# A change to a kernel

A Trainium2 kernel in raw Bass. Each change is traced through the code before it is run; then its result is given, and at the end why.

## The inputs

From the reference program:

~~~python
kernel_name = 'mk_macaron_d1_jaxref_r4_a1d12e'
_drawn_inputs = setup_inputs
def setup_inputs(seed: int=0):
    np.random.seed(seed)
    _w = jnp.asarray
    def _L0_attn_setup():
        import jax, jax.numpy as jnp
        import numpy as np
        D_MODEL = 512
        key = jax.random.key(seed)
        kx, kw, kb = jax.random.split(key, 3)
        B, T, D = (4, 1024, D_MODEL)
        x = jax.random.normal(kx, (B, T, D), dtype=jnp.float32)
        scale = 1.0 / np.sqrt(D)
        W = jax.random.uniform(kw, (D, 3 * D), dtype=jnp.float32, minval=-scale, maxval=scale)
        b = jax.random.uniform(kb, (3 * D,), dtype=jnp.float32, minval=-scale, maxval=scale)
        return {'x': x, 'W': W, 'b': b}
    _L0_attn_in = _L0_attn_setup()
    def _L0_ffn_setup():
        import jax, jax.numpy as jnp
        import numpy as np
        EPS = 1e-06
        Q_B = 128.0
        def layer_norm(x):
            mean = jnp.mean(x, axis=-1, keepdims=True)
            var = jnp.var(x, axis=-1, keepdims=True)
            return (x - mean) / jnp.sqrt(var + EPS)
        def absmax_quant(x):
            gamma = jnp.max(jnp.abs(x), axis=-1, keepdims=True)
            x_hat = jnp.clip(x * Q_B / gamma, -Q_B + EPS, Q_B - EPS)
            return x_hat * gamma / Q_B
        def ternarize_weights(w):
            gamma = jnp.mean(jnp.abs(w))
            return jnp.sign(jnp.round(w / (gamma + EPS))) * gamma
        def bitlinear(x, w):
            xn = layer_norm(x)
            x_hat = xn + jax.lax.stop_gradient(absmax_quant(xn) - xn)
            w_hat = w + jax.lax.stop_gradient(ternarize_weights(w) - w)
            return jnp.einsum('bsd,od->bso', x_hat, w_hat)
        key = jax.random.key(seed)
        k1, k2, k3 = jax.random.split(key, 3)
        B, S, D = (4, 512, 512)
        x = jax.random.normal(k1, (B, S, D), dtype=jnp.float32)
        w_fc = jax.random.normal(k2, (4 * D, D), dtype=jnp.float32) / np.sqrt(D)
        w_proj = jax.random.normal(k3, (D, 4 * D), dtype=jnp.float32) / np.sqrt(4 * D)
        return {'x': x, 'w_fc': w_fc, 'w_proj': w_proj}
    _L0_ffn_in = _L0_ffn_setup()
    _d = {'L0_attn_x': _L0_attn_in['x'], 'L0_attn_W': _L0_attn_in['W'], 'L0_attn_b': _L0_attn_in['b'], 'L0_ffn_w_fc': _L0_ffn_in['w_fc'], 'L0_ffn_w_proj': _L0_ffn_in['w_proj']}
    _x0 = _d['L0_attn_x']
    _d['L0_attn_x'] = jax.random.normal(jax.random.fold_in(jax.random.key(seed), 1), (2, 2048, 512), dtype=_x0.dtype)
    del _x0
    return _d
def setup_inputs(seed=0):
    import zlib
    import numpy as np
    out = dict(_drawn_inputs(seed))
    spreads = {}
    factors = {'L0_attn_b': 8.0}
    for name, (base, spread) in spreads.items():
        noise = np.random.default_rng([zlib.crc32(name.encode()), seed]).standard_normal(out[name].shape)
        drawn = base * np.exp(spread * noise) if base else spread * noise
        out[name] = jnp.asarray(drawn.astype(out[name].dtype))
    for name, factor in factors.items():
        out[name] = (out[name] * factor).astype(out[name].dtype)
    return out
~~~

## The kernel

This version passes the check below. Parts that the changes do not touch are left out, as marked.

~~~python
from contextlib import ExitStack
import concourse.bass as bass
from concourse import mybir
F32 = mybir.dt.float32
F16 = mybir.dt.float16
F8 = mybir.dt.float8e4
ALU = mybir.AluOpType
ACT = mybir.ActivationFunctionType
AX = mybir.AxisListType
P = 128
EPS_LN = 1e-5
EPS_BIT = 1e-6
XS = 2048.0
XF = 1024.0
US = 1024.0
GS = 2.0 ** -5
TS = GS * US
MU = 256.0
def wait(eng, sem, value):
    if isinstance(value, int) and value <= 0:
        return
    eng.wait_ge(sem, value)
def macaron_kernel(nc, x, WT, W, b, wfT, wpT, out):
    NB, T, D = x.shape
    F = wfT.shape[1]
    DC = D // P
    FB = F // P
    SUB = 4
    TOK = SUB * P
    NT = NB * T // TOK
    TPB = T // TOK
    LAG = 4
    STEPS = 16
    G_RING, P_RING, T_RING = 3, 4, 5
    HD = D // 2
    NS = NT * SUB
# ... lines 37 to 43 left out
    with ExitStack() as ctx:
# ... lines 45 to 48 left out
        X = sb("X", [P, NS, D])
# ... lines 50 to 52 left out
        qT = sb("qT", [P, 2 * DC, TOK], F16)
# ... lines 54 to 56 left out
        Gacc = sb("Gacc", [P, DC, D])
# ... lines 58 to 71 left out
        hlA = region(2048, 2056, F16).rearrange("p (h s d) -> p h s d", h=2, s=SUB)
        hlQ = region(4104, 2048, F16).rearrange("p (s h d) -> p h s d", h=2, s=SUB)
        hlQ_rows = region(4104, 2048, F16).rearrange("p (s k) -> p s k", s=SUB)
        fv = region(6152, 1792)
        vb = region(6152, 1024).rearrange("p (r t) -> p r t", r=2)
        ub = region(7944, 1024).rearrange("p (r t) -> p r t", r=2)
# ... lines 78 to 81 left out
        PIECE = ((0, 512, 0), (512, 512, 8), (1024, 768, 16))
        def row_half(k):
            return fv[:, HD * k:HD * (k + 1)]
        def hl_part(i, h):
            at, w, _ = PIECE[i]
            return hl[:, 2 * at + h * w:2 * at + (h + 1) * w]
        def xT_block(K, k, h, c):
            i = min(k // 2, 2)
            return xT[:, K % 2, PIECE[i][2] + h * PIECE[i][1] // P + 2 * (k - 2 * i) + c, :]
# ... lines 91 to 93 left out
        def wf_quarter(j):
            return wf[:, j // 2, 0:4].rearrange("p (h q) c d -> p q h c d", q=2)[:, j % 2]
# ... lines 96 to 102 stand in the diff
        diag = [[r.rearrange("p (c d) -> p c d", c=DC) for r in (mu_row[o], GD32[o])] for o in (0, 1)]
        low16 = SB[:].rearrange("p j d -> p (j d)").bitcast(F16).rearrange("p (s d) -> p s d", d=D)
        wf_st = X[:, 4 * SUB:8 * SUB, :].rearrange("p (c s) d -> p c (s d)", c=DC)
        wp_st = [X[:, 2 * SUB:4 * SUB, :], region(2048, 4096).rearrange("p (c d) -> p c d", d=D)]
        WT_st = X[:, 6 * SUB:8 * SUB, :]
# ... lines 108 to 118 left out
        rA, nbA = small("rA", NS), small("nbA", NS)
# ... lines 120 to 134 left out
        k1, q1, k2, q2, kk, qq, kv, prod, ip, scol, bsc, sc2 = (
# ... lines 136 to 140 left out
        A = [bank("A0"), bank("A1")]
        S = [bank("S0"), bank("S1")]
# ... lines 143 to 159 left out
        tern_f, tern_p = sem("tern_f"), sem("tern_p")
        tsum_ready, tsum_saved = sem("tsum_ready"), sem("tsum_saved")
        u_chain, u_scale, u_hi, u_lo = (sem(n) for n in ("u_chain", "u_scale", "u_hi", "u_lo"))
        U_landed = [sem(f"U_landed{r}") for r in range(4)]
        ln_stat, ln_aggr, ln_pre, ln_pow, ln_r, ln_v, ln_hi, ln_lo = (
# ... lines 165 to 169 left out
        x_summed, blocks_made = sem("x_summed"), sem("weight_blocks_made")
# ... lines 171 to 184 left out
        post_step, post_pre, post_pow, x_pre, x_sub = (
            sem(n) for n in ("post_step", "post_pre", "post_pow", "x_pre", "x_sub"))
# ... lines 187 to 196 left out
        thr_p, sc_chain, sc_one = sem("thr_p"), sem("sc_chain"), sem("sc_one")
        POST = 9
# ... lines 199 to 206 stand in the diff
                if 0 <= r < 2 * STEPS:
                    return o, r
# ... lines 209 to 214 left out
        def wait_turned_g(eng, Q):
            wait(eng, gT_landed[Q % T_RING], 16 * (Q // T_RING + 1))
        block = ctx.enter_context(nc.Block())
        @block.sync
        def _(sp):
            def turn_x(K, i):
                at, w, block = PIECE[i]
                sp.wait_ge(ln_lo["F"], SUB + 3 * K + i + 1)
                wait(sp, p4_done, 2 * K - 2)
                sp.dma_start(xT[:, K % 2, block:block + 2 * w // P, :], hl[:, 2 * at:2 * (at + w)], transpose=True
                             ).then_inc(xT_landed[i], 16)
# ... lines 226 to 230 left out
            def turn_U(i):
                sp.wait_ge(u_lo, i + 1)
                sp.dma_start(U[:, i // 4, :, :, (i % 4) * P:(i % 4 + 1) * P].rearrange("p h c t -> p (h c) t"),
                             ut_rows[:, i % 4, :], transpose=True).then_inc(U_landed[i % 4], 16)
            def turn_g(Q):
                sp.wait_ge(lo_done, Q + 1)
                wait(sp, proj_done, Q - T_RING + 1)
                sp.dma_start(GT[:, Q % T_RING], GP[:, Q % P_RING, :], transpose=True
                             ).then_inc(gT_landed[Q % T_RING], 16)
            def store(u):
                r = u - NS
                sp.wait_ge(x_sub, u + 1)
                sp.dma_start(out_v[:, r, :], X[:, r, :]).then_inc(out_stored, 16)
            for i in range(SUB):
                sp.dma_start(X[:, i, :], x_v[:, i, :]).then_inc(s_x0[i], 16)
# ... lines 246 to 250 left out
            for n in range(2 * NT):
                if n == NT - 1:
# ... lines 253 to 273 stand in the diff
            store(2 * NS - 1)
            sp.wait_ge(out_stored, 16 * NS)
        @block.gpsimd
        def _(pool):
# ... lines 278 to 293 left out
            def load_WT(c):
                if c == 0:
                    pool.wait_ge(tern_f, 7)
                pool.dma_start(WT_st[:, 2 * c:2 * c + 2, :], WT_v[:, 2 * c:2 * c + 2, :]).then_inc(s_WT, 16)
            def ln_pow_F(k):
                part = f_part(k)
                rsqrt(pw[:, part], ve[:, part], ln_pre["F"], ln_pow["F"], k)
            def sum_rows(K):
                tt = nc.gpsimd.tensor_tensor
                pool.wait_ge(ln_v["F"], SUB + 2 * K + 2)
                pool.wait_ge(ln_lo["F"], SUB + 3 * K)
                tt(row_half(S1), row_half(S3), row_half(A22), ALU.add).then_inc(x_summed, 1)
                pool.wait_ge(x_summed, 4 * K + 1)
                tt(row_half(S3), row_half(A11), row_half(S3), ALU.subtract).then_inc(x_summed, 1)
                tt(row_half(S2), row_half(S1), row_half(A11), ALU.subtract).then_inc(x_summed, 1)
                pool.wait_ge(x_summed, 4 * K + 3)
                tt(row_half(S4), row_half(A12), row_half(S2), ALU.subtract).then_inc(x_summed, 1)
# ... lines 311 to 331 stand in the diff
                    for h in range(2):
# ... lines 333 to 335 left out
                    last.then_inc(gd_ready, 1)
# ... lines 337 to 362 stand in the diff
                if r == STEPS:
                    rsqrt(ip[:], prod[:], red_chain, s_pow, o, RC)
                if nxt:
                    ln_pow_F(2 * n + 2)
                if n == 1:
# ... lines 368 to 376 stand in the diff
            ln_pow_F(0)
            pool.wait_ge(s_wp[3], 16)
            load_x(2)
# ... lines 380 to 394 stand in the diff
        @block.tensor
        def _(pe):
            def fc0(s):
                i, j = sub_quarter(0, s)
                wait(pe, gelu_done, s - 1)
                pe.wait_ge(x0_saved, i + 1)
                for c in range(DC):
                    pe.wait_ge(tern_f, c + 1 if j == 0 else DC + j)
# ... lines 403 to 407 left out
            def product(G, dst, rows, block, start, done):
                for c in range(2):
                    for h in range(2):
                        last = nc.tensor.matmul(dst[:], xT_block(G // 2, rows, h, c), wf[:, G % 2, block, c, :],
# ... lines 412 to 414 left out
            def fc(n, s):
                G, t = SUB * (n - 1) + s // 4, s % 4
# ... lines 417 to 423 stand in the diff
                    pe.wait_ge(gelu_done, STEPS - 1 if G == 0 else STEPS + 4 * (G - 1) + 1)
# ... lines 425 to 427 left out
                    else:
                        pe.wait_ge(gelu_done, STEPS + 4 * (G - 1) + 2)
# ... lines 430 to 441 left out
            def proj(n, s):
                i, j = sub_quarter(n, s)
                Q = STEPS * n + s
# ... lines 445 to 514 left out
            def quad(o, r):
                if r in (4, 6):
                    h = (r - 4) // 2
                    pe.wait_ge((g_hi, g_lo)[h], DC * (o + 1))
                    if h == 0:
                        pe.wait_ge(x_sub, SUB)
                        wait(pe, qd, QN * o)
# ... lines 522 to 525 left out
                    for i in range(DC - 1):
                        for j in range(i + 1, DC):
                            last = nc.tensor.transpose(ps[:, k * P:(k + 1) * P], GH[o][:, h, i, j * P:(j + 1) * P],
# ... lines 529 to 535 stand in the diff
                    for j in range(2):
                        for b in range(DC):
                            for c in range(DC):
                                for h in range(2):
                                    last = nc.tensor.matmul(SQ[:, 8 * j + 2 * b:8 * j + 2 * b + 2],
# ... lines 541 to 547 stand in the diff
                        last = nc.tensor.matmul(SQ[:, c * P:(c + 1) * P], ones32[:], diag[o][0][:, c, :],
                                                start=True, stop=True)
                    last.then_inc(mrow_ready, 1)
                if r in Q_STEP:
                    k = Q_STEP.index(r)
# ... lines 553 to 619 left out
        def _(act):
            def row0(s):
                buf = vb if s < 2 else ub
                act.wait_ge(ln_r["F"], 4)
                nc.scalar.activation(buf[:, s % 2, :], X[:, s, :], ACT.Identity, bias=nbF[:, s:s + 1],
                                     scale=rf[:, s:s + 1]).then_inc(ln_v["F"], 1)
                act.wait_ge(ln_v["F"], s + 1)
                nc.scalar.activation(hl0[:, 0, s, 0:D], buf[:, s % 2, :], ACT.Copy).then_inc(ln_hi["F"], 1)
# ... lines 628 to 633 stand in the diff
                nc.scalar.activation(ub[:, s % 2, :], X[:, at, :], ACT.Identity, bias=nbA[:, at:at + 1],
                                     scale=rA[:, at:at + 1]).then_inc(ln_v["Q"], 1)
                act.wait_ge(ln_v["Q"], SUB * k + s + 1)
                nc.scalar.activation(hlQ[:, 0, s, 0:D], ub[:, s % 2, :], ACT.Copy).then_inc(ln_hi["Q"], 1)
            def high_A(k, s):
# ... lines 639 to 645 stand in the diff
                    act.wait_ge(ln_v["F"], SUB + 2 * K + 1)
                else:
                    act.wait_ge(x_summed, 4 * K + 2 * i)
                wait(act, xT_landed[i], 16 * K)
                nc.scalar.activation(hl_part(i, 0), fv[:, at:at + w], ACT.Copy).then_inc(ln_hi["F"], 1)
            def copy_p1(G):
                act.wait_ge(p1_done, G + 1)
                nc.scalar.activation(H[(G + 1) % 2][:], H[G % 2][:], ACT.Copy).then_inc(p1_copied, 1)
            def save_p5(G):
                act.wait_ge(p5_done, G + 1)
                wait(act, c22_made, G)
                nc.scalar.activation(E5[:], HG[:], ACT.Copy).then_inc(p5_saved, 1)
            def gelu(n, s):
                i, j = sub_quarter(n, s)
                Q = STEPS * n + s
# ... lines 661 to 671 left out
            def high(n, s):
                Q = STEPS * n + s
# ... lines 674 to 678 left out
            def square(n, s):
                i, j = sub_quarter(n, s)
                Q = STEPS * n + s
                wait(act, sq_done, Q)
                nc.scalar.activation(dump, gf[:, Q % G_RING, :], ACT.Square, saturate=False,
                                     accum_out=g_sq[:, n % 2, i, j:j + 1]).then_inc(sq_done, 1)
            def quad(o, r):
                if 0 <= r < DC:
                    if r == 0:
                        act.wait_ge(gram_saved, DC * TPB * (o + 1))
                    nc.scalar.activation(GH[o][:, 0, r, r * P:D], Gacc[:, r, r * P:D], ACT.Copy).then_inc(g_hi, 1)
                if r == 5:
                    act.wait_ge(gt_ready, 2 * o + 1)
                    k = 0
                    for i in range(DC - 1):
                        w = DC - 1 - i
                        last = nc.scalar.activation(
                            GH[o][:, 0, i + 1:DC, i * P:(i + 1) * P],
# ... lines 697 to 716 stand in the diff
                    high(0, s)
                    square(0, s)
                    hooks(s)
                    rows(0, s, False, False, True)
            def tile(n, with_gram, with_q, nxt, hooks=None):
                for s in range(STEPS):
                    G, t = SUB * (n - 1) + s // 4, s % 4
                    if t == 0:
                        copy_p1(G)
# ... lines 726 to 733 stand in the diff
                        square(n, s - 1)
# ... lines 735 to 737 left out
                            high(n, q)
# ... lines 739 to 745 stand in the diff
                        hooks(s)
# ... lines 747 to 750 left out
            def abs_sum(src, dst, view=turned):
                wait(act, abs_act, sums_done[0])
                nc.scalar.activation(view, src, ACT.Abs, accum_out=dst).then_inc(abs_act, 1)
# ... lines 754 to 765 left out
            for i in range(SUB):
                act.wait_ge(x0_turned, i + 1)
                nc.scalar.activation(xT0[:, :, i * P:(i + 1) * P],
                                     X0[i][:].bitcast(F16).rearrange("p (k t) -> p k t", k=2 * DC), ACT.Copy
# ... lines 770 to 773 left out
            def first(b):
# ... lines 775 to 784 stand in the diff
                                             ).then_inc(u_hi, 1)
# ... lines 786 to 791 left out
            for n in range(4, 2 * NT):
                tile(n, n <= NT, NT - 1 <= n < 2 * NT - 2, n < 2 * NT - 1)
                if n == NT - 2:
                    act.wait_ge(gu_ready, 2 * DC)
# ... lines 796 to 803 stand in the diff
            def ln_stats(kind, k, s, row):
                V.bn_stats((st if kind == "F" else stA)[:, s, :], X[:, row, :]).then_inc(ln_stat[kind], 1)
            def ln_var(kind, k):
                stats, c = (stA, slice(0, SUB)) if kind == "A" else (st, f_part(k))
                A0 = 5 * k
                dve.wait_ge(ln_stat[kind], SUB * (k + 1) if kind == "A" else SUB + 2 * k)
                V.tensor_tensor(msum[:, c], stats[:, c, 1], stats[:, c, 4], ALU.add).then_inc(ln_aggr[kind], 1)
                V.tensor_tensor(mdif[:, c], stats[:, c, 1], stats[:, c, 4], ALU.subtract).then_inc(ln_aggr[kind], 1)
                V.tensor_tensor(vsum[:, c], stats[:, c, 2], stats[:, c, 5], ALU.add).then_inc(ln_aggr[kind], 1)
                dve.wait_ge(ln_aggr[kind], A0 + 2)
                V.scalar_tensor_tensor(vdif[:, c], mdif[:, c], D / 4.0, mdif[:, c], ALU.mult, ALU.mult
                                       ).then_inc(ln_aggr[kind], 1)
                mean = mF[:, c] if kind == "F" else mA[:]
                V.tensor_scalar(mean, msum[:, c], 0.5, None, ALU.mult).then_inc(ln_mean[kind], 1)
# ... lines 818 to 822 left out
                    V.tensor_scalar(veA[:], tot, 1.0 / D, EPS_LN, ALU.mult, ALU.add).then_inc(ln_pre["A"], 1)
# ... lines 824 to 827 left out
            def scale_A(k):
                dve.wait_ge(ln_pow["A"], k + 1)
                V.tensor_scalar(rA[:, bass.ts(k, SUB)], pwA[:], XS, None, ALU.mult).then_inc(ln_r["A"], 1)
                dve.wait_ge(ln_r["A"], 2 * k + 1)
                dve.wait_ge(ln_mean["A"], k + 1)
                V.scalar_tensor_tensor(nbA[:, bass.ts(k, SUB)], mA[:], -1.0, rA[:, bass.ts(k, SUB)],
                                       ALU.mult, ALU.mult).then_inc(ln_r["A"], 1)
# ... lines 835 to 837 left out
                V.tensor_tensor(zz[:, c], rz[:, c], vtot[:, c], ALU.mult).then_inc(ln_r["F"], 1)
                dve.wait_ge(ln_r["F"], 4 * k + 2)
                dve.wait_ge(ln_pow["F"], k + 1)
                V.scalar_tensor_tensor(rf[:, c], pw[:, c], XF, zz[:, c], ALU.mult, ALU.mult).then_inc(ln_r["F"], 1)
                dve.wait_ge(ln_r["F"], 4 * k + 3)
                dve.wait_ge(ln_mean["F"], k + 1)
                V.scalar_tensor_tensor(nbF[:, c], mF[:, c], -1.0, rf[:, c], ALU.mult, ALU.mult).then_inc(ln_r["F"], 1)
            def low0(s):
                buf = vb if s < 2 else ub
                dve.wait_ge(ln_hi["F"], s + 1)
# ... lines 848 to 871 stand in the diff
                                    ).then_inc(ln_v["F"], 1)
            def low_F(K, i):
                at, w, _ = PIECE[i]
                dve.wait_ge(ln_hi["F"], SUB + 3 * K + i + 1)
                V.tensor_tensor(hl_part(i, 1), fv[:, at:at + w], hl_part(i, 0), ALU.subtract
                                ).then_inc(ln_lo["F"], 1)
            def seed_c12(G):
                dve.wait_ge(p6_done, G + 1)
                dve.wait_ge(p5_saved, G + 1)
                V.tensor_tensor(HG[:], H[G % 2][:], E5[:], ALU.add).then_inc(c12_seeded, 1)
            def make_c22(G):
                Q = STEPS + 4 * G + 2
                dve.wait_ge(p7_done, G + 1)
                wait(dve, sq_done, Q - G_RING + 1)
                V.tensor_tensor(gf[:, Q % G_RING, :], H[G % 2][:], E5[:], ALU.add).then_inc(c22_made, 1)
            def hidden(n, s):
                Q = STEPS * n + s
                g = GP[:, Q % P_RING, :]
                dve.wait_ge(hi_done, Q + 1)
                V.scalar_tensor_tensor(g[:, D:2 * D], gf[:, Q % G_RING, :], kap[:, 0:1], g[:, 0:D],
                                       ALU.mult, ALU.subtract).then_inc(lo_done, 1)
            def post_scalars(n, pair):
# ... lines 894 to 911 left out
            def post_scale(n, pair):
                P0 = POST * (2 * n + pair)
                mine = slice(2 * pair, 2 * pair + 2)
                dve.wait_ge(post_step, P0 + 7)
                dve.wait_ge(post_pow, 2 * n + pair + 1)
                V.scalar_tensor_tensor(cP[:, mine], pwP[:], cs[:, 0:1], zP[:], ALU.mult, ALU.mult
                                       ).then_inc(post_step, 1)
                dve.wait_ge(post_step, P0 + 8)
                V.scalar_tensor_tensor(nmc[:, mine], negm[:], kap[:, 0:1], cP[:, mine], ALU.mult, ALU.mult
                                       ).then_inc(post_step, 1)
            def post_rows(n, pair):
                dve.wait_ge(post_step, POST * (2 * n + pair + 1))
                for i in (2 * pair, 2 * pair + 1):
                    row = SUB * (n % NT) + i
                    V.scalar_tensor_tensor(X[:, row, :], Tsum[:], nmc[:, i:i + 1], X[:, row, :],
                                           ALU.mult, ALU.add).then_inc(x_pre, 1)
            def post_product(n, i):
                row = SUB * (n % NT) + i
                u = SUB * n + i
                dve.wait_ge(x_pre, u + 1)
                dve.wait_ge(proj_done, STEPS - SUB + i + 1 if n == 0 else STEPS * n + 8 * (i // 2) + 6 + 2 * (i % 2))
                V.scalar_tensor_tensor(X[:, row, :], A_of(u)[:], cP[:, i:i + 1], X[:, row, :],
                                       ALU.mult, ALU.add).then_inc(x_sub, 1)
            def gram_add(n, m):
                dve.wait_ge(gram_ready, DC * (n - 1) + m + 1)
                w = D - m * P
                part = S[m % 2][:, 0:w]
                means = () if m == 0 else ((m, w),) if m < DC - 1 else ((m, w), (0, w + 1))
                if (n - 1) % TPB == 0:
                    for c, at in means:
                        V.tensor_scalar(mu[:, c:c + 1], S[m % 2][:, at:at + 1], TS / XS, None, ALU.mult
                                        ).then_inc(mu_saved, 1)
                    V.tensor_scalar(Gacc[:, m, m * P:D], part, GS / XS / XS, None, ALU.mult).then_inc(gram_saved, 1)
                else:
                    for c, at in means:
                        V.scalar_tensor_tensor(mu[:, c:c + 1], S[m % 2][:, at:at + 1], TS / XS, mu[:, c:c + 1],
                                               ALU.mult, ALU.add).then_inc(mu_saved, 1)
                    V.scalar_tensor_tensor(Gacc[:, m, m * P:D], part, GS / XS / XS, Gacc[:, m, m * P:D],
                                           ALU.mult, ALU.add).then_inc(gram_saved, 1)
            def q_add_rows(n, s):
                m = n - (NT - 1)
                row = SUB * m + s
                k = SUB * m + s
                dve.wait_ge(q_ready, k + 1)
                if s >= 2:
                    dve.wait_ge(q_saved, k - 1)
                V.tensor_tensor(q_tmp[:, s % 2, :], S[s % 2][:], Srow, ALU.mult).then_inc(q_mul, 1)
                V.tensor_tensor(X[:, row, :], X[:, row, :], Brow, ALU.add).then_inc(q_add, 1)
                dve.wait_ge(q_mul, k + 1)
                dve.wait_ge(q_add, k + 1)
                V.tensor_tensor(X[:, row, :], X[:, row, :], q_tmp[:, s % 2, :], ALU.add).then_inc(q_saved, 1)
            def quad(o, r):
# ... lines 964 to 993 left out
                if r - 1 in Q_STEP:
                    k = Q_STEP.index(r - 1)
                    b = k % DC
                    if k < DC:
                        term(o, 3 * k, SQ[:], QW[o][0], b, s_qw[0], k, gu=k + 1)
                        term(o, 3 * k + 1, SQ[:], QW[o][1], DC + b, s_qw[1], k, gu=k + 1)
# ... lines 1000 to 1008 stand in the diff
                if mrow:
                    dve.wait_ge(mrow_saved, o + 1)
                else:
                    dve.wait_ge(gu_ready, 2 * DC * o + gu)
# ... lines 1013 to 1019 stand in the diff
                    dve.wait_ge(red_chain, c0[0])
                def chain_v(ins):
# ... lines 1022 to 1042 stand in the diff
                chain(V.tensor_tensor(qq[:], qq[:], q2[:], ALU.add))
                chain(V.tensor_tensor(kk[:], kk[:], r_k, ALU.mult))
                chain(V.tensor_tensor(qq[:], qq[:], r_q, ALU.mult))
                chain(V.tensor_tensor(prod[:], kk[:], qq[:], ALU.mult))
                chain_v(V.tensor_tensor(kv[:], bv, k1[:], ALU.mult))
# ... lines 1048 to 1050 left out
            def quad_scale_end(o):
                def chain_v(ins):
                    c1[0] += 1
                    ins.then_inc(sc_chain, 1)
                    dve.wait_ge(sc_chain, c1[0])
                c1 = [5 * o + 4]
                n_q = bn[:, 0:DC]
# ... lines 1058 to 1066 left out
            def stats_F(n, p, with_q):
# ... lines 1068 to 1072 left out
                for i in (2 * p, 2 * p + 1):
                    ln_stats("F", n + 1, i, SUB * t + i)
            def next_rows(n, s, with_q):
# ... lines 1076 to 1094 stand in the diff
                for s in range(STEPS):
# ... lines 1096 to 1174 stand in the diff
                    dve.wait_ge(*pieces[-1])
                V.tensor_scalar(low, src, theta[:, j, 1:2], None, ALU.is_lt).then_inc(low_ready, 1)
                dve.wait_ge(low_ready, len(pieces) + 1)
                V.scalar_tensor_tensor(dst, src, theta[:, j, 0:1], low, ALU.is_gt, ALU.subtract, saturate=False
# ... lines 1179 to 1243 left out
            def column_max(k):
                dve.wait_ge(s_WT, 16 * 4)
                r = slice(4 * k, 4 * k + 4)
# ... lines 1247 to 1255 stand in the diff
                    dve.wait_ge(u_chain, 3)
                    V.tensor_tensor(acol[:], acol[:], babs[:], ALU.max).then_inc(u_chain, 1)
                    dve.wait_ge(u_chain, 4)
                    V.reciprocal(ra[:], acol[:]).then_inc(u_chain, 1)
# ... lines 1260 to 1267 stand in the diff
                                               ut[:, i % 4, 0, :], ALU.mult, ALU.subtract).then_inc(u_lo, 1)
# ... lines 1269 to 1308 left out
~~~

## The check

Each version is built for the chip and then run in the instruction-level simulator with its race detector on. The run must end, and the outputs must be finite and agree with the reference within bounds. A version can fail by a data race, a semaphore race, a deadlock, NaN or inf, wrong values, a read of memory that it has not written, or a refusal by the build. The simulator fills memory that was never written with NaN and refuses most reads of bytes that still belong to an earlier tile.

## Change 1, to the kernel above

~~~diff
--- before.py
+++ after.py
@@ -96,7 +96,8 @@
         xT0 = qT
         q_tmp = muT[:].rearrange("p (r d) -> p r d", r=2)
         GH = [region(a, 2048, F16).rearrange("p (h c d) -> p h c d", h=2, c=DC) for a in (4104, 2048)]
-        QW = [[ub[:, 0, :], ub[:, 1, :]], [Gacc[:, 0, :], Gacc[:, 1, :]]]
+        q_rows = qT[:].rearrange("p k t -> p (k t)")[:, 0:2048].bitcast(F32)
+        QW = [[q_rows[:, 0:D], q_rows[:, D:2 * D]], [Gacc[:, 0, :], Gacc[:, 1, :]]]
         mu_row = [muT[:, 0:512], Gacc[:, 2, :]]
         GD32 = [muT[:, 512:1024], Gacc[:, 3, :]]
         GD = [r.bitcast(F16).rearrange("p (h c d) -> p h c d", h=2, c=DC) for r in GD32]
@@ -199,8 +200,9 @@
         QN = 4 * DC
         RC = 15
         Q_AT = (2, 4, 6, 8)
-        G_AT = (11, 13, 14, 15)
-        Q_STEP = [10, 12, 14, 16, 18, 20, 22, 24]
+        G_AT = (12, 13, 14, 15)
+        U_AT = ((2, 15), (3, 3), (3, 7), (3, 11))
+        Q_STEP = [11, 13, 15, 17, 19, 21, 23, 25]
         def quad_of(n, s):
             for o in (0, 1):
                 r = STEPS * (n - (TPB * (o + 1) + 1)) + s
@@ -253,21 +255,22 @@
                     for i in range(SUB):
                         turn_q(0, i)
                 for s in range(STEPS):
-                    if n > 0 and s in (0, 3, 4):
-                        turn_x(2 * n - 1, (0, 3, 4).index(s))
-                    if n == 0 and s in (13, 14):
-                        for i in (0,) if s == 13 else (1, 2):
-                            turn_x(0, i)
-                    if 0 < n < 2 * NT - 1 and s == 12:
-                        for i in range(3):
+                    if n > 0 and s in (2, 3, 4):
+                        turn_x(2 * n - 1, s - 2)
+                    if n == 0 and s in (11, 13, 14):
+                        turn_x(0, (11, 13, 14).index(s))
+                    if 0 < n < 2 * NT - 1 and s in (10, 12):
+                        for i in (0,) if s == 10 else (1, 2):
                             turn_x(2 * n, i)
                     if n > NT and s in (4, 6):
                         store(SUB * (n - 1) + (2 if s == 4 else 3))
                     if n >= NT and s in (12, 14):
                         store(SUB * n + (0 if s == 12 else 1))
                     turn_g(STEPS * n + s)
-                    if n in (2, 3) and s in (4, 6, 8, 10):
-                        turn_U(4 * (n - 2) + (s - 4) // 2)
+                    if (n, s - 2) in U_AT or (n, s) == (3, 1):
+                        k = 2 * (U_AT.index((n, s - 2)) if s > 1 else 0)
+                        turn_U(k)
+                        turn_U(k + 1)
                     if NT - 1 <= n < 2 * NT - 2 and s in (6, 7, 8, 9):
                         turn_q(n - (NT - 2), s - 6)
             store(2 * NS - 2)
@@ -311,21 +314,21 @@
             def make_blocks(q):
                 tt, w = nc.gpsimd.tensor_tensor, wf[:, q]
                 tt(w[:, T3], w[:, B22], w[:, B12], ALU.subtract, saturate=False).then_inc(blocks_made, 1)
-                pool.wait_ge(blocks_made, 3 * q + 1)
+                pool.wait_ge(blocks_made, 4 * q + 1)
                 tt(w[:, T2], w[:, T3], w[:, B11], ALU.add, saturate=False).then_inc(blocks_made, 1)
-                pool.wait_ge(blocks_made, 3 * q + 2)
+                pool.wait_ge(blocks_made, 4 * q + 2)
                 tt(w[:, T4], w[:, B21], w[:, T2], ALU.subtract, saturate=False).then_inc(blocks_made, 1)
             def make_T1(q):
                 pool.wait_ge(h_ready, 8 * (q + 1))
                 nc.gpsimd.tensor_tensor(wf[:, q, T1], wf[:, q, B12], wf[:, q, B11], ALU.subtract,
                                         saturate=False).then_inc(blocks_made, 1)
             def tile(n, gram, nxt):
+                sum_rows(2 * n - 1)
                 if n == 1:
                     post(0)
                 post(2 * n - 1)
                 if n == 1:
                     make_T1(1)
-                sum_rows(2 * n - 1)
                 o, r = quad_of(n, 0)
                 if r == 0:
                     pool.wait_ge(g_lo, DC * (o + 1))
@@ -337,26 +340,28 @@
                     load_row(o, 0, DC, 0)
                     load_row(o, 1, 2 * DC, 0)
                 if r == STEPS:
+                    load_row(o, 0, DC + 3, 8)
+                    load_row(o, 1, 2 * DC + 3, 9)
                     load_row(o, 0, 0, 10)
                     load_row(o, 1, 1, 12)
                     load_row(o, 0, 2, 13)
-                    load_row(o, 1, 3, 14)
                 if n < NT - 1:
                     load_x(2 * (n + 1) + 1)
                 if gram:
                     rsqrt(pwA[:], veA[:], ln_pre["A"], ln_pow["A"], n - 1)
+                if r == STEPS:
+                    load_row(o, 1, 3, 14)
                 if n == 1:
                     load_WT(0)
                     load_WT(1)
                 if nxt:
                     ln_pow_F(2 * n + 1)
+                    sum_rows(2 * n)
                 post(2 * n)
                 if n < NT - 2:
                     if n == 4:
                         pool.wait_ge(u_lo, 8)
                     load_x(2 * (n + 2))
-                if nxt:
-                    sum_rows(2 * n)
                 if r == 0:
                     load_row(o, 0, DC + 1, 2)
                     load_row(o, 1, 2 * DC + 1, 3)
@@ -368,9 +373,8 @@
                     load_WT(2)
                     load_WT(3)
                 if r == 0:
-                    for g in range(2, DC):
-                        load_row(o, 0, DC + g, 3 * g - 1)
-                        load_row(o, 1, 2 * DC + g, 3 * g)
+                    load_row(o, 0, DC + 2, 5)
+                    load_row(o, 1, 2 * DC + 2, 6)
             def load_row(o, slot, block, terms):
                 wait(pool, qd, QN * o + terms)
                 pool.dma_start(QW[o][slot], WT_v[:, block, :]).then_inc(s_qw[slot], 16)
@@ -380,15 +384,17 @@
             load_x(3)
             pool.wait_ge(tern_p, 2)
             load_x(4)
+            pool.wait_ge(tern_f, 5)
+            make_blocks(0)
             ln_pow_F(1)
+            make_T1(0)
+            sum_rows(0)
+            pool.wait_ge(tern_f, 7)
+            make_blocks(1)
             pool.wait_ge(tern_p, 4)
             nc.gpsimd.memset(hlA[:, 0, :, D:D + 2], 1.0).then_inc(one_set, 1)
             nc.gpsimd.memset(hlA[:, 1, :, D:D + 2], 0.0).then_inc(one_set, 1)
-            make_blocks(0)
-            sum_rows(0)
             ln_pow_F(2)
-            make_blocks(1)
-            make_T1(0)
             for n in range(1, 2 * NT):
                 tile(n, n <= NT, n < 2 * NT - 1)
             post(4 * NT - 1)
@@ -417,7 +423,7 @@
                 M, N = H[G % 2], H[(G + 1) % 2]
                 if t == 0:
                     if G < 2:
-                        pe.wait_ge(blocks_made, 7 + G)
+                        pe.wait_ge(blocks_made, 4 * (G + 1))
                     if G % 2 == 0:
                         for i in range(3):
                             pe.wait_ge(xT_landed[i], 16 * (G // 2 + 1))
@@ -529,7 +535,7 @@
                                                        id16[:])
                             k += 1
                     last.then_inc(gt_ready, 1)
-                if r == 7:
+                if r == 8:
                     pe.wait_ge(gt_saved, 2 * (o + 1))
                     pe.wait_ge(mu_split, 2 * (o + 1))
                     wait_turned(pe, U_landed, 2)
@@ -541,7 +547,7 @@
                                                             U[:, j, h, c, b * P:(b + 1) * P], mu16[:, c, :],
                                                             start=(c == 0 and h == 0), stop=(c == DC - 1 and h == 1))
                     last.then_inc(mean_ready, 1)
-                if r == 8:
+                if r == 9:
                     pe.wait_ge(mean_saved, o + 1)
                     pe.wait_ge(mu_diag, o + 1)
                     for c in range(DC):
@@ -628,6 +634,7 @@
             def row_Q(k, s):
                 wait_turned(act, qT_landed, k)
                 wait(act, ln_lo["Q"], SUB * k)
+                act.wait_ge(ln_lo["A"], SUB * min(NT - 2 + k, NT))
                 at = SUB * k + s
                 if s >= 2:
                     act.wait_ge(ln_lo["Q"], SUB * k + s - 1)
@@ -639,7 +646,7 @@
                 if s == 0:
                     wait(act, gram_ready, DC * k)
                 act.wait_ge(ln_v["A"], SUB * k + s + 1)
-                nc.scalar.activation(hlA[:, 0, s, 0:D], vb[:, s % 2, :], ACT.Copy).then_inc(ln_hi["A"], 1)
+                nc.scalar.activation(hlA[:, 0, s, 0:D], ub[:, s % 2, :], ACT.Copy).then_inc(ln_hi["A"], 1)
             def high_F(K, i):
                 at, w, _ = PIECE[i]
                 if i == 0:
@@ -697,20 +704,19 @@
                             SQ[:].bitcast(F16)[:, k * P:(k + w) * P].rearrange("p (c d) -> p c d", c=w), ACT.Copy)
                         k += w
                     last.then_inc(gt_saved, 1)
-                if r == 9:
+                if r == 10:
                     act.wait_ge(mrow_ready, o + 1)
                     nc.scalar.activation(mu_row[o], SQ[:], ACT.Copy).then_inc(mrow_saved, 1)
             def rows(n, s, with_gram, with_q, nxt):
                 if n > 0 and s in (0, 1, 3):
                     high_F(2 * n - 1, (0, 1, 3).index(s))
-                if with_gram and s in (7, 8):
-                    for i in (2 * (s - 7), 2 * (s - 7) + 1):
+                if with_gram and s in (7, 9):
+                    for i in (s - 7, s - 6):
                         high_A(n - 1, i)
-                if nxt and s in (11, 12):
-                    for i in (0,) if s == 11 else (1, 2):
-                        high_F(2 * n, i)
-                if with_q and 4 <= s < 8:
-                    row_Q(n - (NT - 2), s - 4)
+                if nxt and s in (9, 11, 12):
+                    high_F(2 * n, (9, 11, 12).index(s))
+                if with_q and s in (1, 2, 3, 5):
+                    row_Q(n - (NT - 2), (1, 2, 3, 5).index(s))
             def tile0(hooks):
                 for s in range(STEPS):
                     gelu(0, s)
@@ -726,8 +732,8 @@
                         save_p5(G)
                         if G > 0:
                             p, at = (n, s) if s > 0 else (n - 1, STEPS)
-                            square(p, at - 2)
-                            square(p, at - 1)
+                            for q in (3, 2, 1):
+                                square(p, at - q)
                     if t == 1:
                         gelu(n, s - 1)
                         high(n, s - 1)
@@ -739,7 +745,6 @@
                     if t == 3:
                         gelu(n, s)
                         high(n, s)
-                        square(n, s - 2)
                     rows(n, s, with_gram, with_q, nxt)
                     quad(*quad_of(n, s))
                     if hooks:
@@ -775,10 +780,9 @@
                 if b == 0:
                     abs_sum_p(2)
             def scaled(n, b):
-                if b in (3, 5):
-                    if b == 3:
-                        act.wait_ge(u_scale, 1)
-                    k = 4 * (n - 2) + b - 3
+                if (n, b) in U_AT:
+                    act.wait_ge(u_scale, 1)
+                    k = 2 * U_AT.index((n, b))
                     for i in (k, k + 1):
                         wait(act, U_landed[i % 4], 16 * (i // 4))
                         nc.scalar.activation(ut[:, i % 4, 0, :], WT_st[:, i, :], ACT.Copy, scale=raS[:, i:i + 1]
@@ -796,8 +800,8 @@
                     act.wait_ge(qd, QN)
                     for i in range(SUB):
                         row_Q(0, i)
-            square(2 * NT - 1, STEPS - 2)
-            square(2 * NT - 1, STEPS - 1)
+            for q in (3, 2, 1):
+                square(2 * NT - 1, STEPS - q)
         @block.vector
         def _(dve):
             V = nc.vector
@@ -848,24 +852,24 @@
                 V.tensor_tensor(hl0[:, 1, s, 0:D], buf[:, s % 2, :], hl0[:, 0, s, 0:D], ALU.subtract
                                 ).then_inc(ln_lo["F"], 1)
             def ln_low(kind, k, s, dst):
-                buf = ub if kind == "Q" else vb
                 dve.wait_ge(ln_hi[kind], SUB * k + s + 1)
-                V.tensor_tensor(dst[:, 1, s, 0:D], buf[:, s % 2, :], dst[:, 0, s, 0:D], ALU.subtract
+                V.tensor_tensor(dst[:, 1, s, 0:D], ub[:, s % 2, :], dst[:, 0, s, 0:D], ALU.subtract
                                 ).then_inc(ln_lo[kind], 1)
             def row_A(k, s):
                 at = SUB * k + s
                 if s < 2:
-                    dve.wait_ge(ln_lo["F"], SUB + 3 * (2 * k + 2))
+                    dve.wait_ge(ln_lo["F"], SUB)
+                    wait(dve, ln_lo["A"], SUB * k)
+                    wait(dve, ln_lo["Q"], SUB * (k - (NT - 2) + 2) if k >= NT - 2 else 0)
                     dve.wait_ge(ln_r["A"], 2 * (k + 1))
                 else:
                     dve.wait_ge(ln_lo["A"], SUB * k + s - 1)
-                V.tensor_scalar(vb[:, s % 2, :], X[:, at, :], rA[:, at:at + 1], nbA[:, at:at + 1], ALU.mult, ALU.add
+                V.tensor_scalar(ub[:, s % 2, :], X[:, at, :], rA[:, at:at + 1], nbA[:, at:at + 1], ALU.mult, ALU.add
                                 ).then_inc(ln_v["A"], 1)
             def row_F(K):
                 p, at = K % 2, SUB * ((K // 2 + 1) % NT) + 2 * (K % 2)
                 dve.wait_ge(ln_r["F"], 4 * (K + 2))
                 dve.wait_ge(ln_lo["F"], SUB + 3 * K)
-                wait(dve, ln_lo["A"], SUB * min(K // 2, NT))
                 for i in range(2):
                     c = 2 * p + i
                     V.tensor_scalar(vb[:, i, :], X[:, at + i, :], rf[:, c:c + 1], nbF[:, c:c + 1], ALU.mult, ALU.add
@@ -1000,9 +1004,9 @@
                         term(o, 3 * k + 2, mu_row[o], QW[o][1], 4 * DC + b, s_qw[1], k, mrow=True)
                     else:
                         term(o, 2 * DC + k, SQ[:], QW[o][k % 2], 2 * DC + b, s_qw[k % 2], DC + b // 2, gu=k + 1, scale=2.0)
-                if r == 26:
-                    quad_scale(o)
-                if r == 29:
+                if r in (27, 28):
+                    quad_scale(o, r - 27)
+                if r == 30:
                     quad_scale_end(o)
             def term(o, t, a, w, col, loaded, load, gu=0, mrow=False, scale=1.0):
                 dve.wait_ge(loaded, 16 * (6 * o + load + 1))
@@ -1013,7 +1017,7 @@
                 wait(dve, qd, QN * o + t)
                 V.scalar_tensor_tensor(q_dump, a, scale, w, ALU.mult, ALU.mult, saturate=False, accum_out=red[:, col:col + 1]
                                        ).then_inc(qd, 1)
-            def quad_scale(o):
+            def quad_scale(o, part):
                 def chain(ins):
                     c0[0] += 1
                     ins.then_inc(red_chain, 1)
@@ -1022,21 +1026,23 @@
                     c1[0] += 1
                     ins.then_inc(sc_chain, 1)
                     dve.wait_ge(sc_chain, c1[0])
-                c0, c1 = [RC * o], [5 * o]
+                c0, c1 = [RC * o + 8 * part], [5 * o]
                 dve.wait_ge(qd, QN * (o + 1))
                 dve.wait_ge(mean_saved, o + 1)
                 kk_, kv_, qq_, mk, mv, mq = (red[:, DC * i:DC * (i + 1)] for i in range(6))
                 bq, bk, bv = (bcol[:, DC * i:DC * (i + 1)] for i in range(3))
                 n_q, n_k = bn[:, 0:DC], bn[:, DC:2 * DC]
                 r_q, r_k = ra[:, 0:DC], ra[:, DC:2 * DC]
-                chain(V.tensor_scalar(mk, mk, MU / US, None, ALU.mult))
-                chain(V.scalar_tensor_tensor(k1[:], n_k, float(T * TS), mk, ALU.mult, ALU.add))
-                chain(V.tensor_scalar(mq, mq, MU / US, None, ALU.mult))
-                chain(V.scalar_tensor_tensor(q1[:], n_q, float(T * TS), mq, ALU.mult, ALU.add))
-                chain(V.tensor_tensor(kk[:], bk, mk, ALU.mult))
-                chain(V.tensor_tensor(kk[:], kk[:], kk_, ALU.add))
-                chain(V.tensor_tensor(qq[:], bq, mq, ALU.mult))
-                chain(V.tensor_tensor(qq[:], qq[:], qq_, ALU.add))
+                if part == 0:
+                    chain(V.tensor_scalar(mk, mk, MU / US, None, ALU.mult))
+                    chain(V.scalar_tensor_tensor(k1[:], n_k, float(T * TS), mk, ALU.mult, ALU.add))
+                    chain(V.tensor_scalar(mq, mq, MU / US, None, ALU.mult))
+                    chain(V.scalar_tensor_tensor(q1[:], n_q, float(T * TS), mq, ALU.mult, ALU.add))
+                    chain(V.tensor_tensor(kk[:], bk, mk, ALU.mult))
+                    chain(V.tensor_tensor(kk[:], kk[:], kk_, ALU.add))
+                    chain(V.tensor_tensor(qq[:], bq, mq, ALU.mult))
+                    chain(V.tensor_tensor(qq[:], qq[:], qq_, ALU.add))
+                    return
                 chain(V.tensor_tensor(k2[:], bk, k1[:], ALU.mult))
                 chain(V.tensor_tensor(kk[:], kk[:], k2[:], ALU.add))
                 chain(V.tensor_tensor(q2[:], bq, q1[:], ALU.mult))
@@ -1076,19 +1082,15 @@
                 K = 2 * n
                 if s == 6:
                     stats_F(n, 0, with_q)
+                if s == 7:
+                    ln_var("F", K + 1)
                 if s == 8:
-                    ln_var("F", K + 1)
-                if s == 9:
                     scale_F(K + 1)
-                if s == 10:
                     row_F(K)
-                if s == 11:
+                if s in (10, 12, 13):
+                    low_F(K, (10, 12, 13).index(s))
+                if s == 12:
                     stats_F(n, 1, with_q)
-                if s == 12:
-                    low_F(K, 0)
-                if s == 13:
-                    low_F(K, 1)
-                    low_F(K, 2)
                 if s == 14:
                     ln_var("F", K + 2)
             def tile0(hooks):
@@ -1096,79 +1098,75 @@
                     hidden(0, s)
                     hooks(s)
                     next_rows(0, s, False)
+            def attention_rows(n, s):
+                k = n - 1
+                for i in {0: (0, 1), 3: (2,), 4: (3,)}.get(s, ()):
+                    dve.wait_ge(x_sub, SUB * k + i + 1)
+                    ln_stats("A", k, i, SUB * k + i)
+                if s == 4:
+                    ln_var("A", k)
+                if s == 6:
+                    scale_A(k)
+                    row_A(k, 0)
+                    row_A(k, 1)
+                if s == 8:
+                    ln_low("A", k, 0, hlA)
+                    ln_low("A", k, 1, hlA)
+                    row_A(k, 2)
+                    row_A(k, 3)
+                if s == 10:
+                    ln_low("A", k, 2, hlA)
+                    ln_low("A", k, 3, hlA)
+                for m in {13: (0,), 14: (1,), 15: (2, 3)}.get(s, ()):
+                    gram_add(n, m)
             def tile(n, with_gram, with_q, nxt, hooks=None, next_q=True):
                 m = n - (NT - 1)
                 for s in range(STEPS):
                     G, t = SUB * (n - 1) + s // 4, s % 4
+                    if t == 0 and G > 0:
+                        hidden(n if s else n - 1, (s - 1) % STEPS)
                     if t == 1:
                         seed_c12(G)
                     if t == 2:
                         make_c22(G)
-                    if t == 0 and G > 0:
-                        hidden(n if s else n - 1, (s - 1) % STEPS)
-                    if t == 3:
-                        if s in (3, 11):
-                            p, i = (n - 1, 2) if s == 3 else (n, 0)
-                            if n == 1 and s == 3:
-                                post_product(0, 0)
-                                post_product(0, 1)
-                            post_product(p, i)
+                    if s == 1 and n == 1:
+                        post_scalars(0, 0)
+                        post_scale(0, 0)
+                        post_rows(0, 0)
+                    if s in (1, 9):
+                        post_scalars(*((n - 1, 1) if s == 1 else (n, 0)))
+                    if s in (2, 10):
+                        p = (n - 1, 1) if s == 2 else (n, 0)
+                        post_scale(*p)
+                        post_rows(*p)
+                    if s in (3, 11):
+                        if n == 1 and s == 3:
+                            post_product(0, 0)
+                            post_product(0, 1)
+                        post_product(*((n - 1, 2) if s == 3 else (n, 0)))
+                    if s in (4, 12):
+                        post_product(*((n - 1, 3) if s == 4 else (n, 1)))
+                    if t in (2, 3):
                         hidden(n, s - 1)
-                    if t == 0 and s in (4, 12):
-                        post_product(*((n - 1, 3) if s == 4 else (n, 1)))
                     if s == 0:
                         scale_F(2 * n)
                         row_F(2 * n - 1)
-                    if s == 1:
-                        if n == 1:
-                            post_scalars(0, 0)
-                            post_scale(0, 0)
-                            post_rows(0, 0)
-                        post_scalars(n - 1, 1)
-                        low_F(2 * n - 1, 0)
-                    if s == 2:
-                        post_scale(n - 1, 1)
-                        post_rows(n - 1, 1)
-                    if s in (3, 4):
+                    if s in (2, 3, 4):
                         low_F(2 * n - 1, s - 2)
-                    if s == 9:
-                        post_scalars(n, 0)
-                    if s == 10:
-                        post_scale(n, 0)
-                        post_rows(n, 0)
+                    if with_q:
+                        if s in (4, 6, 7, 11):
+                            q_add_rows(n, (4, 6, 7, 11).index(s))
+                        if next_q:
+                            for i in {3: (0,), 4: (1,), 6: (2, 3)}.get(s, ()):
+                                ln_low("Q", m + 1, i, hlQ)
                     if hooks:
                         hooks(s)
-                    if with_gram:
-                        for i in {3: (0, 1), 4: (2,), 5: (3,)}.get(s, ()):
-                            dve.wait_ge(x_sub, SUB * (n - 1) + i + 1)
-                            ln_stats("A", n - 1, i, SUB * (n - 1) + i)
-                        if s == 5:
-                            ln_var("A", n - 1)
-                        if s == 6:
-                            scale_A(n - 1)
-                            row_A(n - 1, 0)
-                            row_A(n - 1, 1)
-                        if s == 8:
-                            ln_low("A", n - 1, 0, hlA)
-                            ln_low("A", n - 1, 1, hlA)
-                            row_A(n - 1, 2)
-                            row_A(n - 1, 3)
-                        if s == 9:
-                            ln_low("A", n - 1, 2, hlA)
-                            ln_low("A", n - 1, 3, hlA)
-                        for k in {12: (0,), 14: (1,), 15: (2, 3)}.get(s, ()):
-                            gram_add(n, k)
-                    if with_q:
-                        if s - 1 in Q_AT:
-                            q_add_rows(n, Q_AT.index(s - 1))
-                        if next_q and 5 <= s < 9:
-                            ln_low("Q", m + 1, s - 5, hlQ)
                     if nxt:
                         next_rows(n, s, with_q)
+                    if with_gram:
+                        attention_rows(n, s)
                     quad(*quad_of(n, s))
                     if t == 1:
-                        hidden(n, s - 1)
-                    if t == 2:
                         hidden(n, s - 1)
             def ternary(j, src, dst, low, done):
                 if pieces:
@@ -1247,9 +1245,9 @@
                 V.tensor_reduce(acol[:, r], WT_st[:, r, :], AX.X, ALU.max, apply_absolute_value=True
                                 ).then_inc(u_chain, 1)
             def scaled(n, b):
-                if n == 2 and b in (0, 1):
-                    column_max(b)
-                if n == 2 and b == 1:
+                if n == 2 and b in (7, 11):
+                    column_max((7, 11).index(b))
+                if n == 2 and b == 12:
                     dve.wait_ge(s_b, 16)
                     V.tensor_reduce(babs[:], bcol[:, 0:8].rearrange("p (c a) -> p c a", a=1), AX.X, ALU.max,
                                     apply_absolute_value=True).then_inc(u_chain, 1)
@@ -1260,8 +1258,8 @@
                     dve.wait_ge(u_chain, 5)
                     V.tensor_scalar(raS[:], ra[:], US, None, ALU.mult).then_inc(u_scale, 1)
                     V.tensor_tensor(bn[:], bcol[:, 0:8], ra[:], ALU.mult).then_inc(u_chain, 1)
-                if b in (3, 5):
-                    k = 4 * (n - 2) + b - 3
+                if (n, b) in U_AT:
+                    k = 2 * U_AT.index((n, b))
                     for i in (k, k + 1):
                         dve.wait_ge(u_hi, i + 1)
                         V.scalar_tensor_tensor(ut[:, i % 4, 1, :], WT_st[:, i, :], raS[:, i:i + 1],
~~~

### Trace

1. The diff, hunk by hunk.
   - QW[0] leaves `ub` for the first 2048 F16 columns of `qT`, read as F32.
   - G_AT, U_AT and Q_STEP get new steps.
   - SP: turn_x, turn_g and turn_U are placed at new steps.
   - Pool: make_blocks counts by 4q, sum_rows comes earlier, load_row calls move between tiles, and the prologue is reordered.
   - PE: the blocks_made wait becomes 4(G+1), and quad steps 7 and 8 become 8 and 9.
   - ACT: row_Q gains a wait on ln_lo["A"], high_A reads `ub`, row_Q moves to s = 1, 2, 3, 5, and the squares are batched by three.
   - DVE: ln_low and row_A use `ub`, row_A gains waits on ln_lo["A"] and ln_lo["Q"], row_F loses its ln_lo["A"] wait, quad_scale is split in two, attention_rows is new, and column_max and U_AT follow.

2. Constants. x is (2, 2048, 512), so D = 512, DC = 4, TOK = 512, NT = 4096/512 = 8, TPB = 4 and NS = 32. quad_of gives o = 0 in tiles 5 and 6, and o = 1 in tiles 9 and 10.

3. Does the new QW[0] fit, and is it free? `qT` holds 8·512 = 4096 F16 per partition. Columns 0:2048 make 1024 F32, which is two rows of 512. Loads for o = 0 start in tile 5, behind `pool.wait_ge(g_lo, DC * (o + 1))`, long after xT0 serves tile 0. The later writer, turn_q(0, i), needs rows that ACT makes only after `act.wait_ge(qd, QN)`, with QN = 16 terms complete. That closes it.

4. Do the moved load_row calls still follow the reads of their slots? Term 3k reads slot 0, and terms 3k+1 and 3k+2 read slot 1.
   - Tile 5 loads wait for qd 0, 0, 2, 3, 5, 6.
   - Tile 6 loads wait for 8, 9, 10, 12, 13, then 14.
   - k = 2 now has its terms at r = 16, which is tile 6, s = 0, so qd reaches 9 there. k = 3 falls at s = 2 and k = 4 at s = 4.
   - The 14 needs k = 5 at s = 6. DVE calls `scale_A(k)` in that step, before `quad`, and it needs Pool's pwA rsqrt. Pool issues that rsqrt before the load that waits for 14, so this part has no cycle.

5. make_blocks and make_T1. For q = 0 the increments are 1, 2, 3, then make_T1(0) gives 4. make_blocks(1) waits for 5 and 6 and ends at 7, and make_T1(1) in tile 1 gives 8. PE waits for 4(G+1) = 4 and 8. Pool's tile(1) now runs sum_rows(1) first. It needs row_F(1) (DVE, tile 1, s = 0) and ln_lo["F"] = 4 + 3. low_F(0, ·) is in tile 0, before that. PE's 8 is for G = 1, four steps later. No cycle shows in the printed lines.

6. Row_F without its ln_lo["A"] wait. row_A no longer touches `vb`, so the only earlier users of fv are the previous F rows. `dve.wait_ge(ln_lo["F"], SUB + 3 * K)` covers them. Pool's reads are covered too, because high_F for i = 2 waits for x_summed 4(K−1)+4 before its low part exists. Closed.

7. `ub` now has two users that alternate: row_A/high_A/ln_low A, and ACT's row_Q/ln_low Q. Are their hand-over counts right? First the base of each counter. ln_lo["A"] rises once per `ln_low("A", k, i, hlA)`. attention_rows(n) uses `k = n - 1`, four rows per tile, so the counter is 4n at the end of tile n: 24 after tile 6, 28 after tile 7, 32 after tile 8. The base of zero agrees with row_A's own `dve.wait_ge(ln_lo["A"], SUB * k + s - 1)`. There row_A(k, 2) waits for 4k+1, which ln_low(k, 0) supplies.

8. ACT's side. `act.wait_ge(ln_lo["A"], SUB * min(NT - 2 + k, NT))` gives 24 for k = 0, 28 for k = 1, and 32 for k ≥ 2. row_Q(0, i) runs after ACT's tile 6, under `if n == NT - 2`. DVE finishes 24 in its tile 6, at s = 10. This first trip is satisfiable.

9. Next trip, k = 1. rows calls `row_Q(n - (NT - 2), ...)` with n = 7 at s = 1, so ACT waits there for ln_lo["A"] ≥ 28. The increments 25 to 28 come from attention_rows(7) on DVE, at s = 8 and s = 10 of the same tile. Can DVE get there with ACT stopped at tile 7, s = 1?
   - DVE tile 7, s = 3 runs `ln_low("Q", m + 1, i, hlQ)` with m = 0, i = 0. It waits for ln_hi["Q"] ≥ 4·1 + 0 + 1 = 5.
   - ln_hi["Q"] stands at 4 after row_Q(0). The fifth increment is the last instruction of row_Q(1, 0), the very call that is waiting.

   So DVE cannot pass s = 3, before its s = 8.

10. Could attention_rows run ahead of that low? A second line refuses it as well. row_A(6, 0) has `wait(dve, ln_lo["Q"], SUB * (k - (NT - 2) + 2) ...)`, which is 4·(6 − 6 + 2) = 8. Row_A(6) needs all four Q rows of k = 1 finished, while those rows need all four A rows of k = 6 finished. ACT's high_A(6, i) is also issued only at s = 7 and 9 of tile 7, after the s = 1 wait on the same in-order queue. The cycle has no other source of ln_lo["A"] in the printed lines. DVE's tile calls are left out, but no flags there make the counter reach 28 without high_A(6) from ACT.

11. The same fault repeats for k = 2: tile 8, s = 1 asks for 32, which tile 8 itself produces at s = 10. For k ≥ 3 the cap of 32 is already met. The count would fit the order only if row_Q(1) asked for 24.

12. Remaining places. The square batches of three at t = 0 cover at−3 to at−1, replacing two plus the one removed at t = 3; for G = 3 in tile 1 they are steps 9, 10, 11. make_c22(G) waits for sq_done ≥ 16+4G+2−2 = 4G+16, which is the number finished once the squares before s = 4G have run. quad_scale's chain starts at 15o + 8 for part 1, and part 0 makes exactly 8 chained operations. U_AT yields k = 0, 2, 4, 6 on ACT and DVE, and SP's placements (3,1), (3,5), (3,9), (3,13) give the same four pairs.

13. Forecast. The other moves balance as far as printed. The new ACT wait in row_Q(1, 0) requires A rows that DVE can produce only after the Q row behind that wait. It holds on every schedule, with no dependence on timing, and is met midway, in tile 7. ACT and DVE stop, and the other engines drain into their waits. A deadlock is expected.

Verdict before the run: it deadlocks (chance of passing: 3 in 100).

### Result

The version deadlocked.

~~~text
DeadlockException: Deadlock detected!
simulate(): machine quiescent with 26 timeline(s) still parked — deadlock:
  core 0 I-11478: parked on SemWait { wait: SyncWait { sync_type: semaphore, id: 207, ant_name: Some("x_sub"), wait_mode: sem_ge_imm, wait_value: Some(1), wait_reg: None }, receive_overhead_ns: 7 }
  core 0 I-114: parked on SemWait { wait: SyncWait { sync_type: semaphore, id: 196, ant_name: Some("lo_done"), wait_mode: sem_ge_imm, wait_value: Some(17), wait_reg: None }, receive_overhead_ns: 0 }
  core 0 I-1323: parked on SemWait { wait: SyncWait { sync_type: semaphore, id: 204, ant_name: Some("post_pre"), wait_mode: sem_ge_imm, wait_value: Some(1), wait_reg: None }, receive_overhead_ns: 35 }
  core 0 I-2218: parked on SemWait { wait: SyncWait { sync_type: semaphore, id: 186, ant_name: Some("c12_seeded"), wait_mode: sem_ge_imm, wait_value: Some(1), wait_reg: None }, receive_overhead_ns: 29 }
[cut]
~~~

## Trying a fix

The message stops in tile 1, before the wait of step 9. `x_sub` >= 1 is DVE's wait in the new `attention_rows(1, 0)`: its entry `0: (0, 1)` asks for `SUB * 0 + 0 + 1`. That first increment is `post_product(0, 0)`, which DVE itself issues only at s = 3 of tile 1, so DVE waits on its own later instruction. `c12_seeded` >= 1 and `lo_done` >= 17 need DVE's s = 1. `post_pre` >= 1 needs its `post_scalars(0, 0)`. Later tiles have rows 0 and 1 from s = 11 and 12 of the previous tile, so only k = 0 must take them at s = 3. The same slip, a wait for a count made later, stands in `row_Q` (steps 8 to 11): k = 0, 1, 2, 3 need 24, 24, 28, 32.

~~~diff
--- before.py
+++ after.py
@@ -635,5 +635,5 @@
                 wait_turned(act, qT_landed, k)
                 wait(act, ln_lo["Q"], SUB * k)
-                act.wait_ge(ln_lo["A"], SUB * min(NT - 2 + k, NT))
+                act.wait_ge(ln_lo["A"], SUB * min(NT - 2 + max(k - 1, 0), NT))
                 at = SUB * k + s
                 if s >= 2:
@@ -1101,5 +1101,5 @@
             def attention_rows(n, s):
                 k = n - 1
-                for i in {0: (0, 1), 3: (2,), 4: (3,)}.get(s, ()):
+                for i in {0: (0, 1) if k else (), 3: (2,) if k else (0, 1, 2), 4: (3,)}.get(s, ()):
                     dve.wait_ge(x_sub, SUB * k + i + 1)
                     ln_stats("A", k, i, SUB * k + i)
~~~

At s = 3 of tile 1 the three products stand before `attention_rows`, and row 3 still precedes `ln_var` at s = 4. In `row_Q` the counts 24, 24, 28, 32 name exactly the A rows before each Q row, while `row_A(6)` and `row_A(7)` still wait for 8 and 12 low Q parts, so `ub` keeps strict turns. The remaining risk is in later tiles that the run never reached, chiefly left-out waits around the moved loads and regions. A pass is somewhat likelier than not. Chance of passing: 66 in 100.

The patched version passed the check.

The pass confirms both patched lines together. The run did not try either alone, and the patched version was not run on a chip. The patch cures both cycles. It gives up only the s = 0 place of statistics rows 0 and 1 in tile 1, which the products at s = 3 rule out anyway. That `post_pre` needs `post_scalars(0, 0)` rests on a left-out body and is only likely.

## Why change 1 failed

A wait can be met only by an increment that neither stands behind it on its own in-order queue nor depends on an instruction that does. That follows from the code plus the strict FIFO that the Trainium skill, "PSUM — Partial Sum Buffer", gives for the ScalarE and VectorE queues. Before the change, rows 0 and 1 were taken at s = 3, behind their products. In `row_Q` the same rule spans two engines, ACT and DVE. A chip would hang too, since no later instruction can satisfy either wait.

The trace in hindsight. The outcome was reached by a wrong first cause. Steps 7 to 11 decided it with `row_Q(1, 0)` asking for 28 in tile 7. That cycle is real in the printed code, but the failing run stopped before it. The patched version does not have it: for k = 1 it asks for 24, as step 11 named.

Step 13 is false: "met midway, in tile 7". The first stop is tile 1, s = 0, on `x_sub` ≥ 1. Its "The other moves balance as far as printed" is false too, because of that wait. No step ran `attention_rows` for its first trip; step 7 only counted its lows.

Step 1 is false on one point: `turn_g(STEPS * n + s)` is not placed at a new step. It stands in the diff as an unchanged line.

Step 4 is false on one point: its slot rule holds only for k < DC. Terms 14 and 15 come from `term(o, 2 * DC + k, ...)` with `QW[o][k % 2]`, so they read slots 0 and 1. The load counts that it lists are right.

The DVE tile calls are left out, as step 10 noted. That tile 1 runs with `with_gram` set is borne out by the parked `x_sub` ≥ 1.

To carry over. When a change moves a wait to an earlier step of a software-pipelined loop, run the first tile on that engine's queue: its producer may be a first-tile special case that stands later on the same queue. Where the producer is on another engine, follow what it waits for in turn, in each tile where the count changes.
